# A change to a kernel

A Trainium2 kernel in raw Bass. Each change is traced through the code before it is run; then its result is given, and at the end why.

## The inputs

From the reference program:

~~~python
kernel_name = 'mk_prb_d1_jaxref_r2_8f5741'
~~~

The reference program's inputs, by name, type and shape:

~~~text
L0_attn_x: float32 [2, 4096, 512]
L0_attn_qkv_weight: float32 [1536, 512]
L0_attn_proj_weight: float32 [512, 512]
L0_attn_proj_bias: float32 [512]
L0_ffn_enc_w: float32 [512, 1024]
L0_ffn_enc_b: float32 [1024]
L0_ffn_s2c_w: float32 [1024, 64]
L0_ffn_s2c_b: float32 [64]
L0_ffn_r_w1: float32 [64, 64]
L0_ffn_r_b1: float32 [64]
L0_ffn_r_w2: float32 [64, 8]
L0_ffn_r_b2: float32 [8]
L0_ffn_e_w1: float32 [8, 64, 512]
L0_ffn_e_b1: float32 [8, 512]
L0_ffn_e_w2: float32 [8, 512, 64]
L0_ffn_e_b2: float32 [8, 64]
L0_ffn_c2s_w: float32 [64, 1024]
L0_ffn_c2s_b: float32 [1024]
L0_ffn_dec_w: float32 [1024, 512]
L0_ffn_dec_b: float32 [512]
L0_ffn_ln_g: float32 [512]
L0_ffn_ln_b: float32 [512]
~~~

## The kernel

This version passes the check below. Parts that the changes do not touch are left out, as marked.

~~~python
from contextlib import ExitStack
import concourse.bass as bass
from concourse import mybir
ALU = mybir.AluOpType
ACT = mybir.ActivationFunctionType
AX = mybir.AxisListType
F32 = mybir.dt.float32
F32R = mybir.dt.float32r
I32 = mybir.dt.int32
P = 128
BATCH, SEQ, DIM = 2, 4096, 512
TOK = BATCH * SEQ
BLK = 512
NB = TOK // BLK
NT = BLK // P
TT = TOK // P
KC = DIM // P
HID = 1024
HC = HID // P
MOE = 64
NE = 8
# ... lines 22 to 30 left out
NS = 2 * TOK // BLK + NE - 1
# ... lines 32 to 34 left out
COLUMNS = (("enc_b", HC), ("c2s_b", HC), ("e_b1", NJ), ("r_b1", 1), ("s2c_b", 1), ("r_b2", NE))
# ... lines 36 to 41 left out
def f32(ap):
    return ap.bitcast(F32)
class Sems(dict):
# ... lines 45 to 47 left out
    def __missing__(self, name):
        self[name] = self.ctx.enter_context(self.nc.semaphore(name))
        return self[name]
class Memory(dict):
# ... lines 52 to 54 left out
    def put(self, stages, name, shape, dt=F32):
        size = 4
        for n in shape[1:]:
            size *= n
        step = 512 if size >= 512 else 32
        size = (size + 31) // 32 * 32
        taken = sorted((a, b) for a, b, s in self.placed if set(s) & set(stages))
        at = (self.floor + step - 1) // step * step
        for a, b in taken:
            if at + size <= a:
                break
            at = max(at, (b + step - 1) // step * step)
        assert at + size <= self.nc.sbuf_usable_end, (name, at + size)
        self.placed.append((at, at + size, stages))
        self[name] = self.nc.alloc_sbuf_tensor_at(name, list(shape), dt, offset=at)
        return at
    def split(self, stages, name, shape):
        self.put(stages, name + "_h", shape, F32R)
        at = self.put(stages, name + "_l", shape, F32R)
# ... lines 74 to 78 left out
def place(nc):
    m = Memory(nc)
    put, split = m.put, m.split
# ... lines 82 to 107 left out
    split("A", "enc", [P, KC, HID])
    put("A", "s2c", [P, HC, P], F32R)
    put("A", "s2c_raw", [P, HC, P])
    for i in range(2):
        put("AB", f"xs{i}", [P, 2, KC, BLK], F32R)
    split("AB", "wk", [P, KC, DIM])
    split("AB", "wv", [P, KC, DIM])
    put("AB", "ctok", [P, TT, P])
    put("AB", "lg", [P, TT, NE])
    for i in range(2):
        put("A", f"x{i}", [P, NT, DIM])
    put("A", "sp_t", [P, 2, BLK])
    put("A", "sph", [P, 3, BLK], F32R)
    put("A", "spl", [P, 3, BLK], F32R)
# ... lines 122 to 132 stand in the diff
    put("A", "b2t", [P, NE])
    for i in range(2):
        put("A", f"e1_raw{i}", [P, EH])
        put("A", f"e2_raw{i}", [P, EC, MOE])
        put("A", f"es{i}", [P, 2 * EH + 2], F32R)
    split("BC", "wp", [P, KC, DIM])
    for n in ("kh", "kl"):
# ... lines 140 to 159 left out
    put("AB", "j512", [P, BLK // 32])
    put("AB", "g512", [P, NS])
    put("B", "cmp", [P, NE, BLK // 32])
# ... lines 163 to 169 left out
    for i in range(3):
        put("Cc", f"gt{i}", [P, NT, P])
        put("Cc", f"yo{i}", [P, NT, MOE])
    put("Cc", "ch", [P, 2, BLK], F32R)
    put("Cc", "cl", [P, 2, BLK], F32R)
    put("Cc", "hidh", [P, 4, BLK], F32R)
    put("Cc", "hidl", [P, 4, BLK], F32R)
    put("Cc", "eo", [P, 2, BLK])
    put("c", "c2s_raw", [P, HID])
    put("Cc", "bias2", [P, 2, DIM])
    put("cD", "xsd", [P, 2, KC, BLK], F32R)
    put("D", "rate", [P, 2, BLK])
    put("D", "rateh", [P, 3, BLK], F32R)
    put("D", "ratel", [P, 3, BLK], F32R)
# ... lines 184 to 192 left out
    for n in ("ga", "gb"):
        put("D", n, [P, 2, NT, MOE])
    put("D", "half", [P, NT, MOE])
    put("D", "mo", [P, NT, 2, MOE])
    put("D", "midh", [P, BLK], F32R)
    put("D", "midl", [P, BLK], F32R)
    put("D", "dec_row", [P, DIM])
    for n in ("dsum", "deps", "rc"):
        put("D", n, [P, HEADS])
    at = 0
    for name, n in COLUMNS:
# ... lines 204 to 209 stand in the diff
                ("E0", "E1", "T0", "T1", "S", "R", "C", "L")]
        bE, bT, (bS, bR, bC, bL) = psum[0:2], psum[2:4], psum[4:8]
        x, xs = [T["x0"], T["x1"]], [T["xs0"], T["xs1"]]
        small, ident = T["small"], T["ident"]
        r_w1, r_w2, e_b2 = small[:, 0:P], small[:, P:P + NE], small[:, P + NE:2 * P + NE]
        KV = [(n, c) for c in range(KC) for n in ("wk", "wv")]
        CONSTS = 17
        def expert(e):
            es = T[f"es{e % 2}"]
            return (T[f"e1_raw{e % 2}"], T[f"e2_raw{e % 2}"], es,
                    es[:, EH:2 * EH].rearrange("p (j n) -> p j n", n=P))
        block = ctx.enter_context(nc.Block())
        @block.sync
        def _(sp):
# ... lines 224 to 228 left out
            def load_expert(e):
# ... lines 230 to 232 left out
                sp.dma_start(T[f"e2_raw{e % 2}"][:, :, :], d["e_w2"][:, e * EC * MOE:(e + 1) * EC * MOE]
                             .rearrange("p (j n) -> p j n", n=MOE)).then_inc(S[f"e_in{e % 2}"], 16)
            def store_expert(e):
# ... lines 236 to 239 left out
                sp.dma_start(ew[0:MOE, E1B:E1B + EH], f32(es[0:MOE, 0:EH])).then_inc(S[f"es_stored{e % 2}"], 16)
                sp.dma_start(ew[:, E2:B2 + 2], f32(es[:, EH:2 * EH + 2])).then_inc(S[f"es_stored{e % 2}"], 16)
                sp.dma_start(ew[MOE + 2:P, E1B:E1B + EH], T["zt"][MOE + 2:P, :]).then_inc(S["rows_stored"], 16)
                for r, b1 in enumerate((T["b1h"], T["b1l"])):
                    sp.dma_start(ew[MOE + r, E1B:E1B + EH].rearrange("(j n) -> j n", n=P),
# ... lines 245 to 252 left out
            for i in range(NB):
# ... lines 254 to 256 left out
                sp.dma_start(d["xs"][i], f32(xs[i % 2][:, :, :, :])).then_inc(S[f"xs_stored{i % 2}"], 16)
# ... lines 258 to 261 left out
                if i == 2:
                    sp.wait_ge(S["consts"], CONSTS)
                    sp.dma_start(d["slots"].rearrange("(p a b) c -> p a (b c)", p=P, b=NT),
                                 T["zt"][:, :].unsqueeze(1).broadcast_to([P, NS, BLK])).then_inc(S["rows_stored"], 16)
# ... lines 266 to 277 left out
        def _(pool):
# ... lines 279 to 287 left out
            def norm(i):
                pool.wait_ge(S["mv_out"], i * NT + NT)
                wait(pool, S["norm_out"], i * NT)
                pool.tensor_tensor(T["ve"][:, :], T["mv"][:, :, 1], T["eps"][:, :], ALU.add).then_inc(S["ve_out"], 1)
# ... lines 292 to 298 left out
            pool.memset(T["tri8"][:, :, :], float(BLK)).then_inc(S["consts"], 1)
# ... lines 300 to 306 left out
            pool.iota(T["j512"][:, :], pattern=[[BLK, BLK // 32]], base=0, channel_multiplier=0,
# ... lines 308 to 313 left out
        def _(act):
            def turn(i, c):
# ... lines 316 to 319 left out
                act.activation(xs[i % 2][:, 0, c, :], bT[c % 2][:, :], ACT.Copy).then_inc(S["xh_out"], 1)
            def weights(n, c):
                act.activation(T[n + "_h"][:, c, :], T[n + "_raw"][:, c, :], ACT.Copy).then_inc(S["wh_out"], 1)
            def encode(i, m):
# ... lines 324 to 326 left out
                act.activation(T["sp_t"][:, m % 2, :], bE[m % 2][:, :], ACT.Tanh, bias=T["enc_b"][:, m:m + 1],
                               scale=0.5).then_inc(S["sp_out"], 1)
                act.wait_ge(S["sp_out"], n + 1)
                wait(act, S["s2c_done"], n - 2)
                act.activation(T["sph"][:, n % 3, :], T["sp_t"][:, m % 2, :], ACT.Copy).then_inc(S["sph_out"], 1)
            def content(i):
                act.wait_ge(S["s2c_done"], i * HC + HC)
                if i == 0:
                    act.wait_ge(S["prepared"], 9)
                wait(act, S["ctr_done"], i)
                wait(act, S["contl_out"], i)
                act.activation(T["cont"][:, :], bS[:, :], ACT.Identity, bias=T["s2c_b"], scale=0.5)\
                    .then_inc(S["cont_out"], 1)
            def router(i):
                act.wait_ge(S["rt1_done"], i + 1)
                wait(act, S["rhl_out"], i)
                act.activation(T["rh"][:, :], bR[:, :], ACT.Relu, bias=T["r_b1"]).then_inc(S["rh_out"], 1)
                act.wait_ge(S["ctok_out"], i + 1)
                act.activation(T["ctok"][:, i * NT:(i + 1) * NT, MOE:P], T["ctok"][:, i * NT:(i + 1) * NT, 0:MOE],
# ... lines 346 to 351 left out
            act.activation(T["s2c"][:, :, 0:MOE], T["s2c_raw"][:, :, 0:MOE], ACT.Copy).then_inc(S["wh_out"], 1)
            act.wait_ge(S["cols_in"], 16)
            act.wait_ge(S["prepared"], 3)
            for i in range(NB):
                for m in range(HC):
# ... lines 357 to 361 left out
                    if i == 0 and m == 3:
                        act.wait_ge(S["b_done"], 2)
                        act.activation(T["b1h"][:, :], bC[0:NJ, 0:P], ACT.Copy).then_inc(S["b1h_out"], 1)
# ... lines 365 to 373 left out
                    if i >= 8 and m == 4:
# ... lines 375 to 379 left out
                        act.activation(es2[:, :, 0:MOE], raw2[:, :, :], ACT.Copy).then_inc(S["esh_out"], 1)
# ... lines 381 to 383 left out
        def _(pe):
            def turn(i, c):
# ... lines 386 to 388 left out
                for t in range(NT):
                    k = pe.transpose(bT[c % 2][:, t * P:(t + 1) * P], x[i % 2][:, t, c * P:(c + 1) * P], ident[:, :])
                k.then_inc(S["turned"], 1)
            def encode(i, m):
                wait(pe, S["sp_out"], i * HC + m - 1)
                s = slice(m * P, (m + 1) * P)
                for c in range(KC):
                    if m == 0:
                        pe.wait_ge(S["xl_out"], i * KC + c + 1)
                        if i == 0:
                            pe.wait_ge(S["wl_out"], c + 1)
                    k = pass3(pe, bE[m % 2][:, :], T["enc_h"][:, c, s], T["enc_l"][:, c, s], xs[i % 2][:, 0, c, :],
                              xs[i % 2][:, 1, c, :], c == 0, c == KC - 1)
                k.then_inc(S["enc_done"], 1)
            def content(i, m):
# ... lines 404 to 407 left out
                pe.matmul(bS[:, :], T["s2c"][:, m, :], T["sph"][:, n % 3, :], start=(m == 0), stop=False)
                pe.matmul(bS[:, :], T["s2c"][:, m, :], T["spl"][:, n % 3, :], start=False, stop=(m == HC - 1))\
                    .then_inc(S["s2c_done"], 1)
            def router(i):
                pe.wait_ge(S["contl_out"], i + 1)
                wait(pe, S["rh_out"], i)
                pass3(pe, bR[:, :], T["r1h"][:, :], T["r1l"][:, :], T["conth"][:, :], T["contl"][:, :], True, True)\
# ... lines 415 to 417 left out
                else:
                    pe.wait_ge(S["prepared"], 11)
                for t in range(NT):
                    k = pe.transpose(bC[:, t * P:(t + 1) * P], T["cont"][:, t * P:(t + 1) * P], ident[:, :])
                k.then_inc(S["ctr_done"], 1)
            def logits(i):
                pe.wait_ge(S["rhl_out"], i + 1)
                if i:
                    pe.wait_ge(S["lg_out"], i)
                else:
# ... lines 428 to 435 stand in the diff
            for i in range(NB):
                for m in range(HC):
                    encode(i, m)
                    if i == 0 and m == 1:
                        pe.wait_ge(S["wl_out"], KC + 1)
                        pe.wait_ge(S["prepared"], 2)
                        pe.wait_ge(S["cols_in"], 16)
                        pe.wait_ge(S["small_in"], 16)
                        for c in range(HC):
                            k = pe.matmul(bL[:, 0:2], T["s2c"][:, c, :], T["ones"][:, 0:2], start=(c == 0),
                                          stop=(c == HC - 1))
                        k.then_inc(S["s2c_summed"], 1)
                        pe.transpose(bC[0:NJ, 0:P], T["e_b1"], ident[:, :]).then_inc(S["b_done"], 1)
                        pe.transpose(bC[:, P:2 * P], e_b2, ident[:, :]).then_inc(S["b_done"], 1)
# ... lines 450 to 453 left out
                    if m == 3 and i:
                        router(i - 1)
                    if m == 5 and i:
                        logits(i - 1)
                    if i + 1 < NB:
                        if i == 0 and m >= 4:
                            turn(1, m - 4)
# ... lines 461 to 467 stand in the diff
        def _(dve):
            def stats(i, t):
                if t == 0:
                    dve.wait_ge(S[f"x_in{i % 2}"], 16 * (i // 2) + 16)
                dve.bn_stats(T["st"][:, t, :], x[i % 2][:, t, :]).then_inc(S["stat_out"], 1)
                if t == NT - 1:
                    dve.wait_ge(S["stat_out"], i * NT + NT)
# ... lines 475 to 477 left out
            def norm(i, t):
                dve.wait_ge(S["rs_out"], i + 1)
                dve.wait_ge(S["mv_out"], i * NT + NT)
                dve.tensor_scalar(x[i % 2][:, t, :], x[i % 2][:, t, :], T["mv"][:, t, 0:1], T["rs"][:, t:t + 1],
                                  ALU.subtract, ALU.mult).then_inc(S["norm_out"], 1)
            def turn(i, c):
                dve.wait_ge(S["xh_out"], i * KC + c + 1)
                dve.tensor_tensor(xs[i % 2][:, 1, c, :], bT[c % 2][:, :], f32(xs[i % 2][:, 0, c, :]), ALU.subtract)\
                    .then_inc(S["xl_out"], 1)
            def weights(n, c, at):
                dve.wait_ge(S["wh_out"], at)
                dve.tensor_tensor(T[n + "_l"][:, c, :], T[n + "_raw"][:, c, :], f32(T[n + "_h"][:, c, :]), ALU.subtract)\
                    .then_inc(S["wl_out"], 1)
            def encode(i, m):
# ... lines 492 to 494 left out
                dve.tensor_tensor(T["spl"][:, n % 3, :], T["sp_t"][:, m % 2, :], f32(T["sph"][:, n % 3, :]), ALU.subtract)\
                    .then_inc(S["spl_out"], 1)
            def content(i):
                dve.wait_ge(S["cont_out"], i + 1)
                wait(dve, S["rt1_done"], i)
                dve.tensor_copy(T["conth"][:, :], T["cont"][:, :]).then_inc(S["conth_out"], 1)
                dve.wait_ge(S["conth_out"], i + 1)
                dve.tensor_tensor(T["contl"][:, :], T["cont"][:, :], f32(T["conth"][:, :]), ALU.subtract)\
                    .then_inc(S["contl_out"], 1)
            def router(i):
                dve.wait_ge(S["rh_out"], i + 1)
# ... lines 506 to 512 stand in the diff
                                  bC[:, :].rearrange("p (t h c) -> p t c h", t=NT, h=2), AX.X, ALU.add)\
# ... lines 514 to 522 stand in the diff
            for t in range(NT):
                stats(0, t)
            for t in range(NT):
                norm(0, t)
            for c in range(KC):
                turn(0, c)
                weights("enc", c, c + 1)
            dve.wait_ge(S["cols_in"], 16)
            dve.tensor_scalar(T["enc_b"], T["enc_b"], 0.5, None, ALU.mult).then_inc(S["prepared"], 1)
            dve.wait_ge(S["wh_out"], KC + 1)
            dve.tensor_tensor(T["s2c"][:, :, MOE:P], T["s2c_raw"][:, :, 0:MOE], f32(T["s2c"][:, :, 0:MOE]), ALU.subtract)\
                .then_inc(S["wl_out"], 1)
            for i in range(NB):
                for m in range(HC):
                    encode(i, m)
                    if i == 0 and m == 0:
# ... lines 539 to 549 stand in the diff
                            stats(1, t)
                    if i == 0 and m == 2:
                        dve.wait_ge(S["s2c_summed"], 1)
                        dve.scalar_tensor_tensor(out=T["s2c_b"][0:MOE, :], in0=bL[0:MOE, 0:1], scalar=0.5,
                                                 in1=T["s2c_b"][0:MOE, :], op0=ALU.mult, op1=ALU.add)
                        dve.tensor_scalar(T["s2c_b"][MOE:P, :], bL[MOE:P, 0:1], 0.5, None, ALU.mult)\
                            .then_inc(S["prepared"], 1)
                        for t in range(NT):
                            norm(1, t)
                    if i == 0 and m == 3:
                        dve.wait_ge(S["b1h_out"], 1)
                        dve.tensor_tensor(T["b1l"][:, :], bC[0:NJ, 0:P], f32(T["b1h"][:, :]), ALU.subtract)\
                            .then_inc(S["prepared"], 1)
                        dve.tensor_scalar(T["b2t"][:, :], bC[:, P:P + NE], 0.5, None, ALU.mult).then_inc(S["prepared"], 1)
# ... lines 564 to 588 left out
                    if i >= 8 and m == 5:
# ... lines 590 to 592 left out
                        if e == 0:
                            dve.wait_ge(S["prepared"], 11)
                        dve.tensor_tensor(es[MOE:P, 0:EH], raw1[MOE:P, :], f32(es[MOE:P, 0:EH]), ALU.subtract)\
                            .then_inc(S["es_out"], 1)
                        dve.tensor_copy(f32(es[:, 2 * EH:2 * EH + 2]), T["b2t"][:, e:e + 1].broadcast_to([P, 2]))
                        dve.tensor_tensor(es2[:, :, MOE:P], raw2[:, :, :], f32(es2[:, :, 0:MOE]), ALU.subtract)\
# ... lines 599 to 606 left out
def close_products(dve, T, S, k):
# ... lines 608 to 610 left out
    dve.tensor_tensor(num[:, :, :], total[:, :, 0:P], total[:, :, P:2 * P], ALU.add).then_inc(S["num_out"], 1)
    dve.wait_ge(S["num_out"], k + 1)
    dve.tensor_tensor(numm[:, :, :], num[:, :, :],
                      mask[:, :, :].rearrange("p a b -> p (a b)").unsqueeze(1).broadcast_to([P, KC, P]),
                      ALU.mult).then_inc(S["numm_out"], 1)
def spread_pe(pe, T, S, k, bank):
    pe.wait_ge(S["total_out"], KC * (k + 1))
    for g in range(KC):
        m = pe.transpose(bank[:, g * P:(g + 1) * P], T["total"][:, g, 2 * P:2 * P + 1].broadcast_to([P, P]), T["ident"][:, :])
    m.then_inc(S["ks_done"], 1)
def spread_act(act, T, S, s, k, bank):
    act.wait_ge(S["ks_done"], k + 1)
    act.activation(T[f"ks{s}"][:, :], bank[:, :], ACT.Copy).then_inc(S["ks_out"], 1)
def turn_dve(dve, T, S, k, bank):
    dve.wait_ge(S["vth_out"], k + 1)
    dve.tensor_tensor(T["vtl"][:, :, :], bank[:, :].rearrange("p (g n) -> p g n", g=KC), f32(T["vth"][:, :, :]),
                      ALU.subtract).then_inc(S["vtl_out"], 1)
def project_pe(pe, T, S, k, g, bank):
    pe.wait_ge(S["vtl_out"], k + 1)
    pass3(pe, bank[:, :], T["vth"][:, g, :], T["vtl"][:, g, :], T["wp_h"][:, g, :], T["wp_l"][:, g, :], True, True)\
        .then_inc(S["m_done"], 1)
def project_act(act, T, S, s, k, g, bank):
    act.wait_ge(S["m_done"], k * KC + g + 1)
    act.activation(T[f"mh{s}"][:, g, :], bank[:, :], ACT.Copy).then_inc(S["mh_out"], 1)
def project_dve(dve, T, S, s, k, g, bank):
    dve.wait_ge(S["mh_out"], k * KC + g + 1)
    dve.tensor_tensor(T[f"ml{s}"][:, g, :], bank[:, :], f32(T[f"mh{s}"][:, g, :]), ALU.subtract)\
        .then_inc(S["ml_out"], 1)
def turn_pe(pe, T, S, k, bank):
    pe.wait_ge(S["numm_out"], k + 1)
    for g in range(KC):
        m = pe.transpose(bank[:, g * P:(g + 1) * P], T["numm"][:, g, :], T["ident"][:, :])
    m.then_inc(S["vt_done"], 1)
def turn_act(act, T, S, k, bank):
    act.wait_ge(S["vt_done"], k + 1)
    act.activation(T["vth"][:, :, :], bank[:, :].rearrange("p (g n) -> p g n", g=KC), ACT.Copy)\
        .then_inc(S["vth_out"], 1)
def dispatch_dve(dve, T, S):
    lg, prob, first, second, scr, pos = (T[n] for n in ("lg", "prob", "first", "second", "scr", "pos"))
# ... lines 650 to 652 left out
    def over(t):
        return t[:, :].unsqueeze(2).broadcast_to(wide)
# ... lines 655 to 659 left out
    then(dve.tensor_reduce(s1[:, :], lg[:, :, :], AX.X, ALU.max))
    dve.tensor_tensor(prob[:, :, :], lg[:, :, :], over(s1), ALU.subtract).then_inc(S["lgm_out"], 1)
    yield
    dve.wait_ge(S["exp_out"], 1)
    then(dve.tensor_reduce(s1[:, :], scr[:, :, :], AX.X, ALU.add))
# ... lines 665 to 667 left out
    then(dve.tensor_reduce(m1[:, :], prob[:, :, :], AX.X, ALU.max))
    yield
    earlier = T["w8"][:, :].unsqueeze(1).broadcast_to(wide)
    def pick(p, m, out):
# ... lines 672 to 674 left out
        then(dve.tensor_reduce(s1[:, :], pos[:, :, :], AX.X, ALU.max))
# ... lines 676 to 678 left out
    then(dve.scalar_tensor_tensor(out=prob[:, :, :], in0=first[:, :, :], scalar=-2.0, in1=prob[:, :, :],
                                  op0=ALU.mult, op1=ALU.add))
    then(dve.tensor_reduce(m2[:, :], prob[:, :, :], AX.X, ALU.max))
    yield
    yield from pick(prob, m2, second)
    dve.tensor_tensor(T["picked"][:, :, :], first[:, :, :], second[:, :, :], ALU.add).then_inc(S["picked_out"], 1)
    then(dve.tensor_tensor(s1[:, :], m1[:, :], m2[:, :], ALU.add))
# ... lines 686 to 692 left out
    for shift in (1, 2, 4, 8, 16, 32):
        then(dve.tensor_tensor(b[:, 32:32 + TT, :], a[:, 32:32 + TT, :], a[:, 32 - shift:32 + TT - shift, :], ALU.add))
# ... lines 695 to 697 left out
    then(dve.tensor_tensor(T["cmp"][:, :, :], count.unsqueeze(2).broadcast_to([P, NE, BLK // 32]),
                           T["j512"][:, :].unsqueeze(1).broadcast_to([P, NE, BLK // 32]), ALU.is_gt))
    then(dve.tensor_reduce(T["nt"][:, :], T["cmp"][:, :, :], AX.X, ALU.add))
    then(dve.tensor_tensor(T["prod"][:, :, :], T["nt"][:, :].unsqueeze(1).broadcast_to([P, NE, NE]), T["tri8"][:, :, :],
                           ALU.mult))
    then(dve.tensor_reduce(T["base"][:, :], T["prod"][:, :, :], AX.X, ALU.add))
    then(dve.tensor_tensor(T["late"][:, :, :], T["g512"][:, :].unsqueeze(2).broadcast_to([P, NS, NE]),
                           T["base"][:, :].unsqueeze(1).broadcast_to([P, NS, NE]), ALU.is_ge))
    then(dve.tensor_reduce(T["lates"][:, :], T["late"][:, :, :], AX.X, ALU.add))
    dve.tensor_scalar(T["eidx"][:, :], T["lates"][:, :], -1.0, None, ALU.add).then_inc(S["eidx_out"], 1)
    yield
    dve.wait_ge(S["count_out"], 1)
    then(dve.tensor_tensor(pos[:, :, :], pos[:, :, :], a[:, 31:31 + TT, :], ALU.add))
    then(dve.tensor_tensor(pos[:, :, :], pos[:, :, :], T["base"][:, :].unsqueeze(1).broadcast_to(wide), ALU.add))
    yield
    for out, hot in ((T["idx1"], first), (T["idx2"], second)):
        then(dve.tensor_tensor(scr[:, :, :], hot[:, :, :], pos[:, :, :], ALU.mult))
        then(dve.tensor_reduce(s1[:, :], scr[:, :, :], AX.X, ALU.add))
        dve.tensor_copy(out[:, :], s1[:, :]).then_inc(S["idx_out"], 1)
        yield
# ... lines 718 to 725 stand in the diff
        X_RANK, X_CNT, X_TURN, X_M, X_KS = RANK_AT, RANK_AT + 1, CLOSE_AT + 2, CLOSE_AT + 4, CLOSE_AT + 8
        block = ctx.enter_context(nc.Block())
        @block.sync
        def _(sp):
            sp.dma_start(T["wp_raw"][:, :, :], d["wqp"][1].rearrange("p (c n) -> p c n", c=KC)).then_inc(S["w_in0"], 16)
            for p in range(2, NB):
                sp.wait_ge(S["v_done"], (p - 2) * NT + NT)
                sp.dma_start(f32(xs[p % 2][:, :, :, :]), d["xs"][KV_ORDER[p]]).then_inc(S[f"xsb_in{p % 2}"], 16)
# ... lines 734 to 765 left out
        def _(act):
            def tile(n):
                act.wait_ge(S["k_done"], n + 1)
                wait(act, S["outer_done"], n - 1)
                act.activation(kh[:, n % 2, :], bK[2 * n % 3][:, :], ACT.Relu).then_inc(S["kh_out"], 1)
# ... lines 771 to 773 left out
                act.activation(v[:, n % 2, :, 0:P], bK[(2 * n + 1) % 3][:, :].rearrange("p (g f) -> p g f", g=KC),
                               ACT.Relu).then_inc(S["vh_out"], 1)
            def totals(k):
                act.wait_ge(S["outer_done"], HALF * (k + 1))
                wait(act, S["ks_done"], k)
                for g in range(KC):
                    act.activation(total[:, g, :], bA[g][:, 0:VW], ACT.Copy).then_inc(S["total_out"], 1)
            for n in range(TT):
# ... lines 782 to 785 left out
                if n == X_RANK:
                    act.wait_ge(S["count_done"], 1)
                    act.activation(T["pos"][:, :, :], bX[:, :].rearrange("p (t e) -> p t e", e=NE), ACT.Copy)\
                        .then_inc(S["count_out"], 1)
                if n == X_CNT:
                    act.wait_ge(S["count_done"], 2)
                    act.wait_ge(S["b_consts"], 2)
                    act.activation(T["sc0"][:, 32:32 + TT, :], bX[:, :].rearrange("p (t e) -> p t e", e=NE), ACT.Copy)\
# ... lines 794 to 798 left out
                if n == X_TURN:
                    turn_act(act, T, S, 0, bX)
                if X_M <= n < X_M + KC:
                    project_act(act, T, S, 1, 0, n - X_M, bX)
                if n == X_KS:
                    spread_act(act, T, S, 1, 0, bX)
            totals(1)
        @block.tensor
# ... lines 807 to 826 stand in the diff
                pe.wait_ge(S["kl_out"], n + 1)
                pe.wait_ge(S["vl_out"], n + 1)
                if n == HALF:
                    pe.wait_ge(S["total_out"], KC)
                for g in range(KC):
                    s = slice(g * P, (g + 1) * P)
                    pe.matmul(bA[g][:, 0:VW], kh[:, n % 2, s], v[:, n % 2, g, 0:VW], start=(n % HALF == 0), stop=False)
                    m = pe.matmul(bA[g][:, 0:VW], kl[:, n % 2, s], v[:, n % 2, g, 0:VW], start=False,
                                  stop=(n % HALF == HALF - 1))
                m.then_inc(S["outer_done"], 1)
            for n in range(TT):
# ... lines 838 to 840 left out
                if n == X_RANK:
                    pe.wait_ge(S["picked_out"], 1)
                    pe.wait_ge(S["tri_out"], 4)
                    pe.matmul(bX[:, :], T["tri"][:, :], T["picked"][:, :, :].rearrange("p t e -> p (t e)"), start=True,
                              stop=True).then_inc(S["count_done"], 1)
                if n == X_CNT:
                    pe.wait_ge(S["count_out"], 1)
                    pe.matmul(bX[:, :], T["ones"][:, 0:1].broadcast_to([P, P]),
                              T["picked"][:, :, :].rearrange("p t e -> p (t e)"), start=True, stop=True)\
                        .then_inc(S["count_done"], 1)
                if n == X_TURN:
                    pe.wait_ge(S["count_out"], 2)
                    turn_pe(pe, T, S, 0, bX)
                if X_M <= n < X_M + KC:
                    wait(pe, S["ml_out"], n - X_M)
                    project_pe(pe, T, S, 0, n - X_M, bX)
                if n == X_KS:
                    pe.wait_ge(S["ml_out"], KC)
                    spread_pe(pe, T, S, 0, bX)
# ... lines 860 to 862 left out
        def _(dve):
            def key(n):
                dve.wait_ge(S["kh_out"], n + 1)
                dve.scalar_tensor_tensor(out=kl[:, n % 2, :], in0=bK[2 * n % 3][:, :], scalar=0.0,
                                         in1=f32(kh[:, n % 2, :]), op0=ALU.max, op1=ALU.subtract)\
                    .then_inc(S["kl_out"], 1)
            def value(n):
                dve.wait_ge(S["vh_out"], n + 1)
                dve.scalar_tensor_tensor(out=v[:, n % 2, :, P:2 * P],
                                         in0=bK[(2 * n + 1) % 3][:, :].rearrange("p (g f) -> p g f", g=KC), scalar=0.0,
                                         in1=f32(v[:, n % 2, :, 0:P]), op0=ALU.max, op1=ALU.subtract)\
                    .then_inc(S["vl_out"], 1)
            dve.memset(T["dent"][:, :, :], 1.0).then_inc(S["prepared"], 1)
            dve.wait_ge(S["prepared"], 12)
            for i in range(2):
                k = dve.tensor_copy(v[:, i, :, 2 * P:VW], T["dent"][:, :, 0:2])
            k.then_inc(S["prepared"], 1)
            dve.tensor_copy(T["tri"][:, :], T["trif"][:, :]).then_inc(S["tri_out"], 1)
            dispatch = dispatch_dve(dve, T, S)
            for n in range(TT):
# ... lines 883 to 890 left out
                if n == X_TURN:
                    turn_dve(dve, T, S, 0, bX)
                if 20 <= n < 20 + KC:
                    c = n - 20
                    dve.wait_ge(S["wh_out"], W_WP + c + 1)
                    dve.tensor_tensor(T["wp_l"][:, c, :], T["wp_raw"][:, c, :], f32(T["wp_h"][:, c, :]), ALU.subtract)\
                        .then_inc(S["wl_out"], 1)
                if X_M <= n < X_M + KC:
                    project_dve(dve, T, S, 1, 0, n - X_M, bX)
LAG = 3
W_C2S = W_DEC + HC + KC
def experts(nc, d, T, S):
    with ExitStack() as ctx:
        psum = [ctx.enter_context(nc.psum_tensor("C_" + n, [P, 512], F32)) for n in
                ("H0", "H1", "H2", "H3", "O0", "O1", "T", "Y")]
        bH, bO, bT, bY = psum[0:4], psum[4:6], psum[6], psum[7]
# ... lines 907 to 911 left out
        block = ctx.enter_context(nc.Block())
        @block.sync
        def _(sp):
            def load_slots(g):
                if g >= 3:
                    sp.wait_ge(S["tin_done"], g - 2)
                sp.dma_start(gt[g % 3][:, :, :], d["slots"][g * BLK:(g + 1) * BLK, :]
# ... lines 919 to 935 left out
            for g in range(NS):
# ... lines 937 to 946 left out
                if g == 8:
# ... lines 948 to 950 left out
                    sp.dma_start(f32(T["xsd"][:, :, :, :]), d["xs"][0]).then_inc(S["xsd_in"], 16)
# ... lines 952 to 958 left out
        def _(pool):
            pool.memset(T["eo"][0:MOE, 0, :], 1.0).then_inc(S["c_consts"], 1)
# ... lines 961 to 963 left out
        def _(act):
# ... lines 965 to 968 left out
            def content(g):
# ... lines 970 to 972 left out
                act.activation(ch[:, g % 2, :], bT[:, :], ACT.Copy).then_inc(S["ch_out"], 1)
# ... lines 974 to 979 left out
            for n in range(LAST + LAG):
# ... lines 981 to 989 left out
                if j == 3 and 2 <= g < 2 + len(DEC):
                    name, c = DEC[g - 2]
                    act.wait_ge(S["w_in1" if name == "dec" else "w_in2"], 32)
                    act.activation(T[name + "_h"][:, c, :], T[name + "_raw"][:, c, :], ACT.Copy).then_inc(S["wh_out"], 1)
# ... lines 994 to 1058 left out
        def _(dve):
# ... lines 1060 to 1062 left out
            for i in range(2):
                dve.tensor_copy(cl[MOE:P, i, :], T["eo"][0:MOE, 0, :]).then_inc(S["cl_ones"], 1)
# ... lines 1065 to 1078 left out
            for n in range(LAST + LAG):
# ... lines 1080 to 1090 left out
                if j == 3 and 2 <= g < 2 + len(DEC):
                    name, c = DEC[g - 2]
                    dve.wait_ge(S["wh_out"], W_DEC + g - 1)
                    dve.tensor_tensor(T[name + "_l"][:, c, :], T[name + "_raw"][:, c, :], f32(T[name + "_h"][:, c, :]),
                                      ALU.subtract).then_inc(S["wl_out"], 1)
                if j == 3 and g == 16:
                    dve.wait_ge(S["wh_out"], W_C2S + 1)
                    dve.tensor_tensor(T["c2s"][MOE:P, :], T["c2s_raw"][MOE:P, :], f32(T["c2s"][MOE:P, :]), ALU.subtract)\
                        .then_inc(S["wl_out"], 1)
            for g in range((LAST + LAG - 2) // EC - 1, NS):
                close_tile(g)
def decode(nc, d, T, S, out_dram):
    with ExitStack() as ctx:
        psum = [ctx.enter_context(nc.psum_tensor("D_" + n, [P, 512], F32)) for n in
                ("D0", "D1", "D2", "D3", "X0", "X1", "Y", "R")]
        bD, bX, bY, bR = psum[0:4], psum[4:6], psum[6], psum[7]
        xs, rate, rateh, ratel = (T[n] for n in ("xsd", "rate", "rateh", "ratel"))
# ... lines 1108 to 1115 left out
        def _(sp):
            def load_xs(i):
                sp.wait_ge(S["q_done"], i * NT)
                sp.dma_start(f32(xs[:, :, :, :]), d["xs"][i]).then_inc(S["xsd_in"], 16)
# ... lines 1120 to 1141 left out
        def _(pool):
            def scale(i):
                pool.wait_ge(S["mv_out"], (NB + i) * NT + NT)
                wait(pool, S["added"], i * NT)
                pool.tensor_tensor(T["ve"][:, :], T["mv"][:, :, 1], T["eps4"][:, :], ALU.add).then_inc(S["ve_out"], 1)
# ... lines 1147 to 1176 left out
        def _(act):
            def query(i, t):
# ... lines 1179 to 1181 left out
                act.activation(q[:, n % 2, :], bX[t % 2][:, :], ACT.Relu).then_inc(S["q_out"], 1)
# ... lines 1183 to 1320 left out
        def _(dve):
            def mixture(i):
# ... lines 1323 to 1328 left out
                for t in range(NT):
# ... lines 1330 to 1332 left out
                    dve.scalar_tensor_tensor(out=mo[:, t, :, :], in0=gb[:, i % 2, t, :].unsqueeze(1).broadcast_to(wide),
                                             scalar=T["w2"][:, n:n + 1],
                                             in1=half[:, t, :].unsqueeze(1).broadcast_to(wide),
                                             op0=ALU.mult, op1=ALU.add).then_inc(S["mo_out"], 1)
            def products(i, t):
# ... lines 1338 to 1346 left out
                dve.tensor_scalar(T["deps"][:, :], T["dsum"][:, :], DEN_EPS, None, ALU.add).then_inc(S["deps_out"], 1)
                dve.wait_ge(S["deps_out"], n + 1)
                dve.reciprocal(T["rc"][:, :], T["deps"][:, :]).then_inc(S["rc_out"], 1)
            def share(i, t):
# ... lines 1351 to 1353 left out
                dve.tensor_tensor(qn[:, n % 2, :].rearrange("p (h d) -> p h d", d=HD),
                                  q[:, n % 2, :].rearrange("p (h d) -> p h d", d=HD),
                                  T["rc"][:, :].unsqueeze(2).broadcast_to(heads), ALU.mult).then_inc(S["qn_out"], 1)
            def turned(i, t):
                n = i * NT + t
                dve.wait_ge(S["qnh_out"], n + 1)
                dve.tensor_tensor(qnl[:, t, :, :], bR[:, :].rearrange("p (g n) -> p g n", g=KC), f32(qnh[:, t, :, :]),
                                  ALU.subtract).then_inc(S["qnl_out"], 1)
            def residual(i, t):
# ... lines 1363 to 1365 left out
                dve.tensor_tensor(x[i % 3][:, t, :], bX[t % 2][:, :], x[i % 3][:, t, :], ALU.add)\
                    .then_inc(S["res_out"], 1)
            def middle(i):
                dve.wait_ge(S["midh_out"], i + 1)
                dve.tensor_tensor(midl[:, :], bY[:, :], f32(midh[:, :]), ALU.subtract).then_inc(S["midl_out"], 1)
            def rates(i, k):
                n = i * HC + k
                dve.wait_ge(S["rateh_out"], n + 1)
                dve.tensor_tensor(ratel[:, n % 3, :], rate[:, k % 2, :], f32(rateh[:, n % 3, :]), ALU.subtract)\
                    .then_inc(S["ratel_out"], 1)
            def decoded(i, t):
                dve.wait_ge(S["dec_done"], i * NT + t + 1)
                wait(dve, S[f"stored{i % 2}"], 16 * NT * (i // 2))
                dve.tensor_tensor(out[i % 2][:, t, :], bD[t][:, :], T["dec_row"][:, :], ALU.add).then_inc(S["biased"], 1)
# ... lines 1380 to 1387 left out
            def norm(i, t):
                n = i * NT + t
                dve.wait_ge(S["mv_out"], (NB + i) * NT + NT)
                dve.scalar_tensor_tensor(out=out[i % 2][:, t, :], in0=out[i % 2][:, t, :], scalar=T["mv"][:, t, 0:1],
                                         in1=T["ln_g"][:, :], op0=ALU.subtract, op1=ALU.mult).then_inc(S["norm_out"], 1)
            def add(i, t):
# ... lines 1394 to 1397 left out
                dve.scalar_tensor_tensor(out=out[i % 2][:, t, :], in0=out[i % 2][:, t, :], scalar=T["rs"][:, t:t + 1],
                                         in1=x[i % 3][:, t, :], op0=ALU.mult, op1=ALU.add).then_inc(S["added"], 1)
            def decoder_sum():
                dve.wait_ge(S["dec_summed"], 1)
                dve.wait_ge(S["vec_in"], 48)
                dve.scalar_tensor_tensor(out=T["dec_row"][:, :], in0=out[0][:, 1, :], scalar=2.0, in1=bD[0][:, :],
                                         op0=ALU.mult, op1=ALU.add).then_inc(S["row_out"], 1)
            for i in range(-1, NB):
                has_dec, has_att, has_norm = stages(i)
                for s in range(HC):
# ... lines 1408 to 1437 left out
                    if has_norm and s >= HC - 2:
                        add(i - 1, 2 * s - 12)
                        add(i - 1, 2 * s - 11)
# ... lines 1441 to 1447 left out
            for t in range(NT):
                norm(NB - 1, t)
                add(NB - 1, t)
def build(nc, d, out_dram):
    d = dict(d)
    d["xs"] = nc.dram_tensor("xs_scratch", [NB, P, 2, KC, BLK], F32).ap()
    d["ew"] = nc.dram_tensor("ew_scratch", [NE, P, EW], F32).ap()
    d["slots"] = nc.dram_tensor("slots_scratch", [NS * BLK, P], F32).ap()
    d["eo"] = nc.dram_tensor("eo_scratch", [NS * BLK, MOE], F32).ap()
    with ExitStack() as ctx:
        S = Sems(nc, ctx)
        T = place(nc)
        front(nc, d, T, S)
        keyvalue(nc, d, T, S)
        experts(nc, d, T, S)
        decode(nc, d, T, S, out_dram)
def kernel(**inputs):
    import numpy as np
    import concourse.bacc as bacc
    from concourse.bass_utils import run_bass_kernel_spmd
    a = {k.removeprefix("L0_ffn_").removeprefix("L0_attn_"): np.asarray(v) for k, v in inputs.items()}
    def chunked(m):
        c = m.shape[0] // P
        return m.reshape(c, P, -1).transpose(1, 0, 2).reshape(P, -1)
    def every(v):
        return np.broadcast_to(v.reshape(1, -1), (P, v.size))
# ... lines 1474 to 1476 left out
    vectors = {
# ... lines 1478 to 1480 left out
        "r_b1": twice(a["r_b1"].reshape(MOE, 1)),
        "s2c_b": twice(a["s2c_b"].reshape(MOE, 1)),
        "r_b2": every(a["r_b2"]),
    }
    host = {
        "x": a["x"].reshape(TOK // P, P, DIM),
        "enc_w": chunked(a["enc_w"]),
        "s2c_w": np.concatenate([chunked(a["s2c_w"]).reshape(P, HC, MOE)] * 2, axis=2).reshape(P, HC * P),
        "e_w1": twice(a["e_w1"].transpose(1, 0, 2).reshape(MOE, NE * EH)),
        "e_w2": chunked(a["e_w2"].reshape(NE * EH, MOE)),
        "c2s_w": twice(a["c2s_w"]),
        "dec_w": chunked(a["dec_w"]),
        "small": np.concatenate([twice(np.concatenate([a["r_w1"], a["r_w1"]], axis=1)), twice(a["r_w2"]),
# ... lines 1494 to 1511 left out
~~~

## The check

Each version is built for the chip and then run in the instruction-level simulator with its race detector on. The run must end, and the outputs must be finite and agree with the reference within bounds. A version can fail by a data race, a semaphore race, a deadlock, NaN or inf, wrong values, a read of memory that it has not written, or a refusal by the build. The simulator fills memory that was never written with NaN and refuses most reads of bytes that still belong to an earlier tile.

## Change 1, to the kernel above

~~~diff
--- before.py
+++ after.py
@@ -122,11 +122,11 @@
     for n in ("cont", "rh"):
         put("A", n, [P, BLK])
         put("A", n + "h", [P, BLK], F32R)
-        put("A", n + "l", [P, BLK], F32R)
+    put("A", "contl", [P, BLK], F32R)
     put("A", "small", [P, SMALL])
     for n in ("r1h", "r1l"):
         put("A", n, [P, P], F32R)
-    put("A", "r2", [P, NE], F32R)
+    put("A", "r2", [P, 2 * NE], F32R)
     put("A", "zt", [P, BLK])
     for n in ("b1h", "b1l"):
         put("A", n, [NJ, P], F32R)
@@ -204,6 +204,13 @@
         m[name] = m["cols"][:, at:at + n]
         at += n
     return m
+def key_value(pe, T, S, bank, xs, t, name):
+    o = slice(t * P, (t + 1) * P)
+    for c in range(KC):
+        pe.matmul(bank[:, :], xs[:, 0, c, o], T[f"w{name}_h"][:, c, :], start=(c == 0), stop=False)
+        pe.matmul(bank[:, :], xs[:, 0, c, o], T[f"w{name}_l"][:, c, :], start=False, stop=False)
+        k = pe.matmul(bank[:, :], xs[:, 1, c, o], T[f"w{name}_h"][:, c, :], start=False, stop=(c == KC - 1))
+    k.then_inc(S[f"{name}_done"], 1)
 def front(nc, d, T, S):
     with ExitStack() as ctx:
         psum = [ctx.enter_context(nc.psum_tensor("A_" + n, [P, 512], F32)) for n in
@@ -428,8 +435,7 @@
                     pe.wait_ge(S["prepared"], 9)
                 for t in range(NT):
                     s = slice(t * P, (t + 1) * P)
-                    pe.matmul(bL[:, t * NE:(t + 1) * NE], T["rhh"][:, s], T["r2"][:, :], start=True, stop=False)
-                    k = pe.matmul(bL[:, t * NE:(t + 1) * NE], T["rhl"][:, s], T["r2"][:, :], start=False, stop=True)
+                    k = pe.matmul(bL[:, t * 2 * NE:(t + 1) * 2 * NE], T["rhh"][:, s], T["r2"][:, :], start=True, stop=True)
                 k.then_inc(S["logits_done"], 1)
             for c in range(KC):
                 turn(0, c)
@@ -461,7 +467,11 @@
                         elif i and m % 2:
                             turn(i + 1, m // 2)
             content(NB - 1, HC - 2)
+            pe.wait_ge(S["wl_out"], KC + 1 + 2 * KC)
+            pe.wait_ge(S["sp_out"], NB * HC)
+            key_value(pe, T, S, bE[0], xs[0], 0, "k")
             content(NB - 1, HC - 1)
+            key_value(pe, T, S, bE[1], xs[0], 0, "v")
             router(NB - 1)
             logits(NB - 1)
         @block.vector
@@ -506,7 +516,7 @@
                 wait(dve, S["logits_done"], i)
                 dve.tensor_copy(T["rhh"][:, :], T["rh"][:, :]).then_inc(S["rhh_out"], 1)
                 dve.wait_ge(S["rhh_out"], i + 1)
-                dve.tensor_tensor(T["rhl"][:, :], T["rh"][:, :], f32(T["rhh"][:, :]), ALU.subtract)\
+                dve.tensor_tensor(T["rhh"][MOE:P, :], T["rh"][MOE:P, :], f32(T["rhh"][MOE:P, :]), ALU.subtract)\
                     .then_inc(S["rhl_out"], 1)
                 dve.wait_ge(S["ctr_done"], i + 1)
                 dve.tensor_reduce(T["ctok"][:, i * NT:(i + 1) * NT, 0:MOE],
@@ -514,9 +524,12 @@
                     .then_inc(S["ctok_out"], 1)
             def logits(i):
                 dve.wait_ge(S["logits_done"], i + 1)
-                dve.tensor_tensor(T["lg"][:, i * NT:(i + 1) * NT, :],
-                                  bL[:, 0:NT * NE].rearrange("p (t e) -> p t e", e=NE),
-                                  T["r_b2"].unsqueeze(1).broadcast_to([P, NT, NE]), ALU.add).then_inc(S["lg_out"], 1)
+                lg = T["lg"][:, i * NT:(i + 1) * NT, :]
+                parts = bL[:, 0:2 * NT * NE].rearrange("p (t h e) -> p t h e", h=2, e=NE)
+                dve.tensor_tensor(lg, parts[:, :, 0, :], T["r_b2"].unsqueeze(1).broadcast_to([P, NT, NE]), ALU.add)\
+                    .then_inc(S["lg_half"], 1)
+                dve.wait_ge(S["lg_half"], i + 1)
+                dve.tensor_tensor(lg, parts[:, :, 1, :], lg, ALU.add).then_inc(S["lg_out"], 1)
             dve.memset(T["rh"][:, 0:2], 1.0).then_inc(S["prepared"], 1)
             dve.wait_ge(S["prepared"], 1)
             dve.tensor_copy(T["ones"][:, :], T["rh"][:, 0:2]).then_inc(S["prepared"], 1)
@@ -539,11 +552,11 @@
                         dve.tensor_scalar(T["c2s_b"], T["c2s_b"], 0.5, None, ALU.mult).then_inc(S["prepared"], 1)
                         dve.wait_ge(S["small_in"], 16)
                         dve.tensor_copy(T["r1h"][:, :], r_w1).then_inc(S["prepared"], 1)
-                        dve.tensor_copy(T["r2"][:, :], r_w2).then_inc(S["prepared"], 1)
+                        dve.tensor_copy(T["r2"][:, 0:NE], r_w2).then_inc(S["prepared"], 1)
                         dve.wait_ge(S["prepared"], 6)
                         dve.tensor_tensor(T["r1l"][:, :], r_w1, f32(T["r1h"][:, :]), ALU.subtract)\
                             .then_inc(S["prepared"], 1)
-                        dve.tensor_tensor(T["r2"][MOE:P, :], r_w2[MOE:P, :], f32(T["r2"][MOE:P, :]), ALU.subtract)\
+                        dve.tensor_tensor(T["r2"][:, NE:2 * NE], r_w2, f32(T["r2"][:, 0:NE]), ALU.subtract)\
                             .then_inc(S["prepared"], 1)
                     if i == 0 and m == 1:
                         for t in range(NT):
@@ -718,8 +731,8 @@
 def keyvalue(nc, d, T, S):
     with ExitStack() as ctx:
         psum = [ctx.enter_context(nc.psum_tensor("B_" + n, [P, 512], F32)) for n in
-                ("A0", "A1", "A2", "A3", "KV0", "KV1", "KV2", "X")]
-        bA, bK, bX = psum[0:4], psum[4:7], psum[7]
+                ("KV0", "KV1", "KV2", "A0", "A1", "A2", "A3", "X")]
+        bK, bA, bX = psum[0:3], psum[3:7], psum[7]
         xs = [T["xs0"], T["xs1"]]
         kh, kl, v, total = T["kh"], T["kl"], T["v"], T["total"]
         HALF = TT // 2
@@ -807,20 +820,15 @@
         def _(pe):
             def project(n, name):
                 use = 2 * n + (name == "v")
+                if use < 2:
+                    return
                 m, was_v = divmod(use - 3, 2)
                 if use >= 3:
                     pe.wait_ge(S["vl_out" if was_v else "kl_out"], m + 1)
                 p, t = divmod(n, NT)
                 if t == 0 and p >= 2 and name == "k":
                     pe.wait_ge(S[f"xsb_in{p % 2}"], 16 * (p // 2))
-                o = slice(t * P, (t + 1) * P)
-                xh, xl = xs[p % 2][:, 0], xs[p % 2][:, 1]
-                for c in range(KC):
-                    pe.matmul(bK[use % 3][:, :], xh[:, c, o], T[f"w{name}_h"][:, c, :], start=(c == 0), stop=False)
-                    pe.matmul(bK[use % 3][:, :], xh[:, c, o], T[f"w{name}_l"][:, c, :], start=False, stop=False)
-                    k = pe.matmul(bK[use % 3][:, :], xl[:, c, o], T[f"w{name}_h"][:, c, :], start=False,
-                                  stop=(c == KC - 1))
-                k.then_inc(S[f"{name}_done"], 1)
+                key_value(pe, T, S, bK[use % 3], xs[p % 2], t, name)
             def outer(n):
                 if n == 0:
                     pe.wait_ge(S["prepared"], 13)
~~~

### Trace

1. The diff, in order.
 - place: `rhl` is dropped, `contl` is put on its own, `r2` grows to [P, 16].
 - `key_value(pe, T, S, bank, xs, t, name)` is a new helper with 12 matmuls and one increment of `k_done` or `v_done`.
 - PE `logits`: one matmul per t into `bL[:, t*16:(t+1)*16]`.
 - PE tail of front: waits on `wl_out` 13 and `sp_out` 128, then `key_value` into `bE[0]` and `bE[1]` from `xs[0]`.
 - DVE `router`: the low part goes into `rhh[MOE:P]`.
 - DVE `logits`: two adds, with a new semaphore `lg_half`.
 - DVE setup: `r2[:, 0:8]` high, `r2[:, 8:16]` low.
 - keyvalue: PSUM order becomes KV0..KV2, A0..A3, X. `project` returns for use < 2 and otherwise calls the helper.

2. Space. `rhl` frees 2048 bytes per partition and `r2` adds 32 bytes. `contl` keeps its shape and dtype, and stage A shrinks. The loop over ("cont", "rh") still makes `conth` and `rhh`. The printed uses of `rhl` (a PE matmul, which reads it, and the DVE subtract, which writes it) are both replaced.

3. Does the new split give the right logits? The host `small` holds r_w1 doubled in columns and rows, so bR rows 64..127 repeat rows 0..63, and `r_b1` is doubled too. After the copy, `rhh` rows 0..63 are the rounded value h. After the subtract, rows 64..127 are rh - h. `r2` is doubled in rows: columns 0..7 are w_h and columns 8..15 are w - w_h, in both halves. Contraction over 128 rows gives (h + l)·w_h and (h + l)·w_l. Their sum is the full product; the old form gave the same four terms.

4. Is the in-place `rhh[MOE:P, :]` write ordered? `tensor_copy` increments `rhh_out`, then `dve.wait_ge(S["rhh_out"], i + 1)`, then the subtract reads rh and rhh from partition 64 and increments `rhl_out`. PE logits(i) waits for `rhl_out` i+1. For i = 1 the copy first waits for `logits_done` 1, so PE has finished reading block 0; for i = 15 it waits for 15. ACT rewrites `rh` only after `rhl_out` i, which follows both DVE reads through the `rhh_out` wait. Both inputs start in the same quadrant. No open access remains.

5. `r2` readiness. The `prepared` count is: memset 1, ones 2, enc_b 3, c2s_b 4, r1h 5, r2 high 6, wait for 6, r1l 7, r2 low 8, s2c_b 9. The number of increments is unchanged. logits(0) waits for 9, so all 16 columns are written, and the low write reads columns 0..7 after the wait for 6.

6. `bL` layout. t = 0 writes columns 0..15 and t = 3 writes 48..63, 64 in all. `"p (t h e) -> p t h e"` with h = 2, e = 8 reads column 16t + 8h + e, which matches. Each matmul has start and stop set. The Trainium skill's PSUM page says a first matmul clears bits over the bank but not data, so t = 1 leaves t = 0's values, and nothing accumulates later. The s2c sums in columns 0..1 were read before `prepared` 9.

7. DVE `logits`. The first add has PSUM in0 and the SBUF bias, writes lg and increments `lg_half`. The wait is i+1: 1 for block 0, 16 for block 15. The second add has one PSUM input and lg in place at equal addresses. `lg_out` comes from the second, and PE logits(i) waits for `lg_out` i before overwriting bL. That covers the first read too, since the second was issued after `lg_half`. One PSUM input each is legal.

8. Can the two waits in the front tail be met? `wl_out`: enc 4, s2c 1, and the 8 entries of `KV` give 13. The loop that issues KV is left out, but the old `project` used these low parts with no wait of its own on `wl_out`, and `KV` is defined in front. `sp_out` 128 needs ACT encode(15, 7), whose tanh needs `enc_done` 128, already issued by PE. ACT must first finish n = 126, whose `sph` waits for `s2c_done` 124; PE has issued contents up to n = 126 before this wait. content(15, 7), n = 127, is not needed by the tanh of n = 127. The `sp_t` reuse guard is in left-out lines; two slots would ask for `spl_out` 126, fed by n = 125. No cycle shows.

9. Are banks E0 and E1 free? The last encode into `bE[0]` is m = 6 and into `bE[1]` m = 7. Their reader is the Tanh, which increments `sp_out`; `sph` and `spl` read `sp_t`. With 128 reached, neither bank has a reader. The open content group lies in bank S, so the helper's start flags clear other banks only.

10. Is `xs[0]` the right block? Front block 14 fills `xs[0]` and block 15 fills `xs[1]`; turn(15, c) writes `xs[1]`. Keyvalue reloads only from p = 2, so p = 0 already meant the resident `xs[0]`. PE waited for `xl_out` up to 60 for block 14. The DRAM store only reads. The first overwrite, p = 2, waits for `v_done` 4, reached only after t = 3.

11. Do the results survive to keyvalue? Front lists E0, E1 first and keyvalue lists KV0, KV1 first, each [P, 512] F32, one bank apiece; eight tensors fill eight banks. With the ExitStack unwound and banks handed out in order, bE[0] = KV0 and bE[1] = KV1. use 0 maps to bK[0] and use 1 to bK[1]. A0 moves to bank 3, so the first outer does not touch them. ACT tile(0) waits for `k_done` 1, already given by front. project(1, "k") is use 2, bank 2, xs t = 1. use 3 goes to bK[0] after `kl_out` 1, and use 4 to bK[1] after `vl_out` 1. The last, n = 63, has uses 126 and 127, and `k_done` ends at 64. The skipped calls drop no wait, since those stand under use >= 3 or under p >= 2.

12. Does moving bA disturb a later phase? `totals(1)` copies bA to SBUF inside keyvalue, and later helpers take a bank argument. No printed line carries another PSUM bank over.

13. Weighing. The riskiest access is the carry of PSUM banks 0 and 1 across the block boundary: it is closed by the reordered name list, with the `sp_out` 128 wait guarding the writes and `k_done` the ACT read. The remaining doubt is the unprinted KV loop behind `wl_out` 13, and the allocator's order. No fault was found on any schedule, so a clean run is expected.

Verdict before the run: it passes the check (chance of passing: 87 in 100).

### Result

The version read memory that it had not written, or went out of bounds.

~~~text
RuntimeError: Attempt to read data for psum tensor B_KV0 (id: 9) accessed memory that's potentially conflicting with
  - A_E0 (line 216, 
~~~

## Why change 1 failed

Another version passed the same check. Against the failing version:

~~~diff
--- before.py
+++ after.py
@@ -211,11 +211,11 @@
         pe.matmul(bank[:, :], xs[:, 0, c, o], T[f"w{name}_l"][:, c, :], start=False, stop=False)
         k = pe.matmul(bank[:, :], xs[:, 1, c, o], T[f"w{name}_h"][:, c, :], start=False, stop=(c == KC - 1))
     k.then_inc(S[f"{name}_done"], 1)
-def front(nc, d, T, S):
+def front(nc, d, T, S, both):
     with ExitStack() as ctx:
         psum = [ctx.enter_context(nc.psum_tensor("A_" + n, [P, 512], F32)) for n in
-                ("E0", "E1", "T0", "T1", "S", "R", "C", "L")]
-        bE, bT, (bS, bR, bC, bL) = psum[0:2], psum[2:4], psum[4:8]
+                ("T0", "T1", "S", "R", "C", "L")]
+        bE, bT, (bS, bR, bC, bL) = both, psum[0:2], psum[2:6]
         x, xs = [T["x0"], T["x1"]], [T["xs0"], T["xs1"]]
         small, ident = T["small"], T["ident"]
         r_w1, r_w2, e_b2 = small[:, 0:P], small[:, P:P + NE], small[:, P + NE:2 * P + NE]
@@ -728,11 +728,11 @@
         then(dve.tensor_reduce(s1[:, :], scr[:, :, :], AX.X, ALU.add))
         dve.tensor_copy(out[:, :], s1[:, :]).then_inc(S["idx_out"], 1)
         yield
-def keyvalue(nc, d, T, S):
+def keyvalue(nc, d, T, S, both):
     with ExitStack() as ctx:
         psum = [ctx.enter_context(nc.psum_tensor("B_" + n, [P, 512], F32)) for n in
-                ("KV0", "KV1", "KV2", "A0", "A1", "A2", "A3", "X")]
-        bK, bA, bX = psum[0:3], psum[3:7], psum[7]
+                ("KV2", "A0", "A1", "A2", "A3", "X")]
+        bK, bA, bX = both + psum[0:1], psum[1:5], psum[5]
         xs = [T["xs0"], T["xs1"]]
         kh, kl, v, total = T["kh"], T["kl"], T["v"], T["total"]
         HALF = TT // 2
@@ -1465,8 +1465,10 @@
     with ExitStack() as ctx:
         S = Sems(nc, ctx)
         T = place(nc)
-        front(nc, d, T, S)
-        keyvalue(nc, d, T, S)
+        with ExitStack() as banks:
+            both = [banks.enter_context(nc.psum_tensor(n, [P, 512], F32)) for n in ("AB_E0", "AB_E1")]
+            front(nc, d, T, S, both)
+            keyvalue(nc, d, T, S, both)
         experts(nc, d, T, S)
         decode(nc, d, T, S, out_dram)
 def kernel(**inputs):
~~~

Change 1 makes the tail of `front` write the first two products with `key_value(pe, T, S, bE[0], xs[0], 0, "k")` and the `bE[1]` call for "v". `bE` is `A_E0` and `A_E1`, tensors opened in `front`'s own `ExitStack`. `keyvalue` opens new tensors, and `if use < 2: return` skips the only writes to `bK[0]` and `bK[1]` before their first read. The first consumer is likely ACT's `act.activation(kh[:, n % 2, :], bK[2 * n % 3][:, :], ACT.Relu)` at n = 0. It reads `B_KV0` while the bytes were last written as `A_E0`. The check's stated rule refuses most reads of bytes that still belong to an earlier tile, and the message names that pair. `B_KV1` over `A_E1` would likely follow (not run).

The passing kernel was protected because `project` wrote each bank under its B name before any read. The repair opens `AB_E0` and `AB_E1` around both phases, passes them as `both`, and shortens each phase's own list to six names, 2 + 6 = 8 banks. Writer and reader then share one tensor, so reuse no longer leans on where the allocator puts a bank. That is a cure.

A chip would likely be unharmed by the failing version. The message confirms the overlap, the Trainium skill's PSUM page says nothing resets PSUM data within a process, and ACT waits on `k_done` (not run).

The trace in hindsight. Step 11 went wrong. It visited the right place and asked "Do the results survive to keyvalue?", but answered only for physical banks: "With the ExitStack unwound and banks handed out in order, bE[0] = KV0 and bE[1] = KV1." The message bears out the overlap for the first bank. What went unchecked is whether a read through `B_KV0` may take bytes written through `A_E0`.

The check's own text says the simulator "refuses most reads of bytes that still belong to an earlier tile". The two `nc.psum_tensor` lists carry the prefixes "A_" and "B_", and `if use < 2: return` leaves no write under the B name before `kh` reads it. Those three printed facts decide the case. Step 13 then called this carry the riskiest access and closed it with the reordered list, which fixes the address and not the owner.

The arithmetic in steps 2 to 10 gives `wl_out` 13, `sp_out` 128, `prepared` 9, 64 logit columns. None of it bears on ownership.

To carry over. When a change carries PSUM data from one phase to the next, check that writer and reader use the same allocated tensor, since at an equal bank address most reads under a new name of bytes written under the old one are refused by this check.
